# Initial credit of one on four more semaphores (t1_done, t2_done, hm_ready, dbu_ready), with every visible wait on them shifted

A Trainium2 kernel in raw Bass, reviewed for correctness before it was run.

## The reference

~~~python
import numpy as np
import jax
import jax.numpy as jnp
def _softmax(x, axis=-1):
    return jax.nn.softmax(x, axis=axis)
def _gelu(x):
    return jax.nn.gelu(x, approximate=True)
def _silu(x):
    return jax.nn.silu(x)
def _sigmoid(x):
    return jax.nn.sigmoid(x)
def _layernorm(x, axis=-1, eps=1e-05):
    m = jnp.mean(x, axis=axis, keepdims=True)
    v = jnp.var(x, axis=axis, keepdims=True)
    return (x - m) / jnp.sqrt(v + eps)
def _scatter_add(tgt, idx, src, axis=0):
    return tgt.at[idx].add(src)
def _segment_sum(src, seg, n):
    return jax.ops.segment_sum(src, seg, n)
kernel_name = 'mk_decoder_preln_d1_seqx_r4_462381'
def setup_inputs(seed: int=0):
    np.random.seed(seed)
    _w = jnp.asarray
    def _rec_inputs():
        import jax
        import jax.numpy as jnp
        _rk = jax.random.key(seed)
        x = -0.000125 + 0.9999 * jax.random.normal(jax.random.fold_in(_rk, 1), (4, 512, 512), jnp.float32)
        _lenS = 512 - jax.random.randint(jax.random.fold_in(_rk, 7), (4,), 0, max(1, 512 // 4) + 1, jnp.int32)
        _lenS2 = 512 - jax.random.randint(jax.random.fold_in(_rk, 8), (4,), 0, max(1, 512 // 4) + 1, jnp.int32)
        fside_BxS2xS2_0 = -3.05549e-07 + 0.0199987 * jax.random.normal(jax.random.fold_in(_rk, 11), (4, 512, 512), jnp.float32)
        _ctx_1024P = jax.random.normal(jax.random.fold_in(_rk, 12), (4, 16, 256), jnp.float32)
        _ctx_1024c = jax.random.dirichlet(jax.random.fold_in(_rk, 512), 0.3 * jnp.ones((16,), jnp.float32), (4, 512))
        _ctx_1024t = jnp.einsum('bsk,bkd->bsd', _ctx_1024c, _ctx_1024P)
        _ctx_1024t = _ctx_1024t * jax.lax.rsqrt(jnp.mean(jnp.square(_ctx_1024t)) + 1e-12) * 0.953939
        ctx_1024 = 6.82029e-06 + 0.0200006 * (_ctx_1024t + 0.3 * jax.random.normal(jax.random.fold_in(_rk, 612), (4, 512, 256), jnp.float32))
        return (x, fside_BxS2xS2_0, ctx_1024)
    x, fside_BxS2xS2_0, ctx_1024 = _rec_inputs()
    def _L0_attn_setup():
        import jax, jax.numpy as jnp
        import numpy as np
        B_, L_, DM, DI, DS, DTR, DC = (1, 512, 512, 1024, 16, 128, 4)
        key = jax.random.key(seed)
        ks = jax.random.split(key, 8)
        s = lambda k, shape, scale: jax.random.normal(k, shape, jnp.float32) * scale
        inp = {'hidden_states': s(ks[0], (B_, L_, DM), 1.0), 'in_proj_weight': s(ks[1], (2 * DI, DM), DM ** (-0.5)), 'conv1d_weight': s(ks[2], (DI, 1, DC), DC ** (-0.5)), 'x_proj_weight': s(ks[3], (DTR + 2 * DS, DI), DI ** (-0.5)), 'dt_proj_weight': s(ks[4], (DI, DTR), DTR ** (-0.5)), 'out_proj_weight': s(ks[5], (DM, DI), DI ** (-0.5))}
        dt = jnp.exp(jax.random.uniform(ks[6], (DI,), jnp.float32) * (np.log(0.1) - np.log(0.001)) + np.log(0.001))
        dt = jnp.clip(dt, 0.0001, None)
        inp['dt_proj_bias'] = dt + jnp.log(-jnp.expm1(-dt))
        inp['A_log'] = jnp.log(jnp.tile(jnp.arange(1, DS + 1, dtype=jnp.float32), (DI, 1)))
        inp['D'] = jnp.ones((DI,), jnp.float32)
        return inp
    _L0_attn_all = _L0_attn_setup()
    _L0_attn_in = {k: v for k, v in _L0_attn_all.items() if k in ('in_proj_weight', 'conv1d_weight', 'x_proj_weight', 'dt_proj_weight', 'dt_proj_bias', 'A_log', 'D', 'out_proj_weight')}
    del _L0_attn_all
    def _L0_xattn_setup():
        import jax, jax.numpy as jnp
        import numpy as np
        EPS = 1e-06
        QMAX = 127.0
        def _smooth_quant_linear(x, w):
            amax_x = jnp.max(jnp.abs(x), axis=0)
            amax_w = jnp.max(jnp.abs(w), axis=0)
            s = jnp.sqrt(jnp.maximum(amax_x, EPS) / jnp.maximum(amax_w, EPS))
            s = jnp.maximum(s, EPS)
            xs = x / s
            ws = w * s
            x_scale = jnp.maximum(jnp.max(jnp.abs(xs), axis=-1, keepdims=True), EPS) / QMAX
            w_scale = jnp.maximum(jnp.max(jnp.abs(ws), axis=-1, keepdims=True), EPS) / QMAX
            x_q = jnp.clip(jnp.round(xs / x_scale), -QMAX, QMAX)
            w_q = jnp.clip(jnp.round(ws / w_scale), -QMAX, QMAX)
            return x_q @ w_q.T * x_scale * w_scale.T
        def _expert_forward(xe, guw, dw):
            h = _smooth_quant_linear(xe, guw)
            gate, up = jnp.split(h, 2, axis=-1)
            a = jax.nn.silu(gate) * up
            return _smooth_quant_linear(a, dw)
        key = jax.random.key(seed)
        k1, k2, k3 = jax.random.split(key, 3)
        E, T, D, I = (8, 512, 512, 256)
        x = jax.random.normal(k1, (E, T, D), dtype=jnp.float32)
        gate_up_weight = jax.random.normal(k2, (E, 2 * I, D), dtype=jnp.float32) * 0.02
        down_weight = jax.random.normal(k3, (E, D, I), dtype=jnp.float32) * 0.02
        return {'x': x, 'gate_up_weight': gate_up_weight, 'down_weight': down_weight}
    _L0_xattn_all = _L0_xattn_setup()
    _L0_xattn_in = {k: v for k, v in _L0_xattn_all.items() if k in ()}
    del _L0_xattn_all
    def _L0_ffn_setup():
        import jax, jax.numpy as jnp
        import numpy as np
        H = 512
        E = 16
        I = 128
        IS = 512
        TOP_K = 2
        B, S = (1, 512)
        key = jax.random.key(seed)
        ks = jax.random.split(key, 9)
        std = 0.02
        return {'hidden_states': jax.random.normal(ks[0], (B, S, H), dtype=jnp.float32), 'gate_w': jax.random.normal(ks[1], (E, H), dtype=jnp.float32) * std, 'w1': jax.random.normal(ks[2], (E, I, H), dtype=jnp.float32) * std, 'w2': jax.random.normal(ks[3], (E, H, I), dtype=jnp.float32) * std, 'w3': jax.random.normal(ks[4], (E, I, H), dtype=jnp.float32) * std, 'ws_gate': jax.random.normal(ks[5], (IS, H), dtype=jnp.float32) * std, 'ws_up': jax.random.normal(ks[6], (IS, H), dtype=jnp.float32) * std, 'ws_down': jax.random.normal(ks[7], (H, IS), dtype=jnp.float32) * std, 'shared_gate_w': jax.random.normal(ks[8], (1, H), dtype=jnp.float32) * std}
    _L0_ffn_all = _L0_ffn_setup()
    _L0_ffn_in = {k: v for k, v in _L0_ffn_all.items() if k in ('gate_w', 'w1', 'w2', 'w3', 'ws_gate', 'ws_up', 'ws_down', 'shared_gate_w')}
    del _L0_ffn_all
    return {'x': x, 'fside_BxS2xS2_0': fside_BxS2xS2_0, 'ctx_1024': ctx_1024, 'L0_attn_in_proj_weight': _L0_attn_in['in_proj_weight'], 'L0_attn_conv1d_weight': _L0_attn_in['conv1d_weight'], 'L0_attn_x_proj_weight': _L0_attn_in['x_proj_weight'], 'L0_attn_dt_proj_weight': _L0_attn_in['dt_proj_weight'], 'L0_attn_dt_proj_bias': _L0_attn_in['dt_proj_bias'], 'L0_attn_A_log': _L0_attn_in['A_log'], 'L0_attn_D': _L0_attn_in['D'], 'L0_attn_out_proj_weight': _L0_attn_in['out_proj_weight'], 'L0_ffn_gate_w': _L0_ffn_in['gate_w'], 'L0_ffn_w1': _L0_ffn_in['w1'], 'L0_ffn_w2': _L0_ffn_in['w2'], 'L0_ffn_w3': _L0_ffn_in['w3'], 'L0_ffn_ws_gate': _L0_ffn_in['ws_gate'], 'L0_ffn_ws_up': _L0_ffn_in['ws_up'], 'L0_ffn_ws_down': _L0_ffn_in['ws_down'], 'L0_ffn_shared_gate_w': _L0_ffn_in['shared_gate_w']}
def reference(x, fside_BxS2xS2_0, ctx_1024, L0_attn_in_proj_weight, L0_attn_conv1d_weight, L0_attn_x_proj_weight, L0_attn_dt_proj_weight, L0_attn_dt_proj_bias, L0_attn_A_log, L0_attn_D, L0_attn_out_proj_weight, L0_ffn_gate_w, L0_ffn_w1, L0_ffn_w2, L0_ffn_w3, L0_ffn_ws_gate, L0_ffn_ws_up, L0_ffn_ws_down, L0_ffn_shared_gate_w):
    import jax
    import jax.numpy as jnp
    def _L0_attn_ref(hidden_states, in_proj_weight, conv1d_weight, x_proj_weight, dt_proj_weight, dt_proj_bias, A_log, D, out_proj_weight):
        import jax, jax.numpy as jnp
        import numpy as np
        B_, L_, DM, DI, DS, DTR, DC = (1, 512, 512, 1024, 16, 128, 4)
        b, l, dm = hidden_states.shape
        di, ds = A_log.shape
        xz = jnp.einsum('ed,bld->bel', in_proj_weight, hidden_states)
        x, z = (xz[:, :di], xz[:, di:])
        x = jax.lax.conv_general_dilated(x, conv1d_weight, window_strides=(1,), padding=[(DC - 1, 0)], dimension_numbers=('NCH', 'OIH', 'NCH'), feature_group_count=di)
        x = jax.nn.silu(x)
        x_dbl = jnp.einsum('pd,bdl->blp', x_proj_weight, x)
        dt, Bc, Cc = jnp.split(x_dbl, [DTR, DTR + ds], axis=-1)
        delta = jnp.einsum('dr,blr->bld', dt_proj_weight, dt) + dt_proj_bias
        delta = jax.nn.softplus(delta)
        A = -jnp.exp(A_log)
        u = jnp.transpose(x, (0, 2, 1))
        def step(h, inputs):
            d_t, B_t, C_t, u_t = inputs
            dA = jnp.exp(d_t[..., None] * A)
            h = h * dA + (d_t * u_t)[..., None] * B_t[:, None, :]
            y = jnp.einsum('bdn,bn->bd', h, C_t)
            return (h, y)
        h0 = jnp.zeros((b, di, ds), hidden_states.dtype)
        xs = (jnp.swapaxes(delta, 0, 1), jnp.swapaxes(Bc, 0, 1), jnp.swapaxes(Cc, 0, 1), jnp.swapaxes(u, 0, 1))
        _, ys = jax.lax.scan(step, h0, xs)
        y = jnp.swapaxes(ys, 0, 1) + u * D
        y = y * jax.nn.silu(jnp.transpose(z, (0, 2, 1)))
        return jnp.einsum('md,bld->blm', out_proj_weight, y)
    def _L0_xattn_ref(x, gate_up_weight, down_weight):
        import jax, jax.numpy as jnp
        import numpy as np
        EPS = 1e-06
        QMAX = 127.0
        def _smooth_quant_linear(x, w):
            amax_x = jnp.max(jnp.abs(x), axis=0)
            amax_w = jnp.max(jnp.abs(w), axis=0)
            s = jnp.sqrt(jnp.maximum(amax_x, EPS) / jnp.maximum(amax_w, EPS))
            s = jnp.maximum(s, EPS)
            xs = x / s
            ws = w * s
            x_scale = jnp.maximum(jnp.max(jnp.abs(xs), axis=-1, keepdims=True), EPS) / QMAX
            w_scale = jnp.maximum(jnp.max(jnp.abs(ws), axis=-1, keepdims=True), EPS) / QMAX
            x_q = jnp.clip(jnp.round(xs / x_scale), -QMAX, QMAX)
            w_q = jnp.clip(jnp.round(ws / w_scale), -QMAX, QMAX)
            return x_q @ w_q.T * x_scale * w_scale.T
        def _expert_forward(xe, guw, dw):
            h = _smooth_quant_linear(xe, guw)
            gate, up = jnp.split(h, 2, axis=-1)
            a = jax.nn.silu(gate) * up
            return _smooth_quant_linear(a, dw)
        return jax.vmap(_expert_forward)(x, gate_up_weight, down_weight)
    def _L0_ffn_ref(hidden_states, gate_w, w1, w2, w3, ws_gate, ws_up, ws_down, shared_gate_w):
        import jax, jax.numpy as jnp
        import numpy as np
        H = 512
        E = 16
        I = 128
        IS = 512
        TOP_K = 2
        B, S = (1, 512)
        b, s, h = hidden_states.shape
        x = hidden_states.reshape(-1, h)
        T = x.shape[0]
        router_logits = x @ gate_w.T
        routing = jax.nn.softmax(router_logits.astype(jnp.float32), axis=-1)
        topw, sel = jax.lax.top_k(routing, TOP_K)
        topw = topw / jnp.sum(topw, axis=-1, keepdims=True)
        topw = topw.astype(x.dtype)
        combine = jnp.zeros((T, E), dtype=x.dtype).at[jnp.arange(T)[:, None], sel].set(topw)
        hmid = jax.nn.silu(jnp.einsum('th,eih->tei', x, w1)) * jnp.einsum('th,eih->tei', x, w3)
        hmid = hmid * combine[:, :, None]
        moe_out = jnp.einsum('tei,ehi->th', hmid, w2)
        shared = jax.nn.silu(x @ ws_gate.T) * (x @ ws_up.T) @ ws_down.T
        shared = jax.nn.sigmoid(x @ shared_gate_w.T) * shared
        return (moe_out + shared).reshape(b, s, h)
    x = x + _L0_attn_ref(_layernorm(x, axis=-1), L0_attn_in_proj_weight, L0_attn_conv1d_weight, L0_attn_x_proj_weight, L0_attn_dt_proj_weight, L0_attn_dt_proj_bias, L0_attn_A_log, L0_attn_D, L0_attn_out_proj_weight)
    x = x + _L0_xattn_ref(_layernorm(x, axis=-1), fside_BxS2xS2_0, ctx_1024)
    x = x + _L0_ffn_ref(_layernorm(x, axis=-1), L0_ffn_gate_w, L0_ffn_w1, L0_ffn_w2, L0_ffn_w3, L0_ffn_ws_gate, L0_ffn_ws_up, L0_ffn_ws_down, L0_ffn_shared_gate_w)
    return x
_drawn_inputs = setup_inputs
def setup_inputs(seed=0):
    import zlib
    import numpy as np
    out = dict(_drawn_inputs(seed))
    spreads = {'L0_attn_D': (1.0, 0.2)}
    factors = {'L0_ffn_gate_w': 3.908,
     'L0_ffn_w1': 3.723,
     'L0_ffn_w2': 3.655,
     'L0_ffn_w3': 3.647,
     'L0_ffn_shared_gate_w': 38.807,
     'L0_ffn_ws_gate': 2.945,
     'L0_ffn_ws_up': 2.902,
     'L0_ffn_ws_down': 2.892}
    for name, (base, spread) in spreads.items():
        noise = np.random.default_rng([zlib.crc32(name.encode()), seed]).standard_normal(out[name].shape)
        drawn = base * np.exp(spread * noise) if base else spread * noise
        out[name] = jnp.asarray(drawn.astype(out[name].dtype))
    for name, factor in factors.items():
        out[name] = (out[name] * factor).astype(out[name].dtype)
    return out
~~~

## The kernel before

This version passed the check below.

Parts that the change does not touch are left out, as marked.

~~~python
from contextlib import ExitStack
import numpy as np
import concourse.bass as bass
from concourse import mybir
F32 = mybir.dt.float32
BF16 = mybir.dt.bfloat16
U32 = mybir.dt.uint32
ALU = mybir.AluOpType
ACT = mybir.ActivationFunctionType
AX = mybir.AxisListType
P = 128
B = 4
T = 512
D = 512
DI = 1024
NS = 16
DTR = 128
TAPS = 4
INT = 256
NE = 16
NSH = 4
TT = T // P
KD = D // P
NBLK = DI // P
QUARTERS = 4
BLK_Q = NBLK // QUARTERS
EXP_Q = (NE + NSH) // QUARTERS
CN = 2
CHUNKS = NS // CN
CH_Q = BLK_Q * CHUNKS
W_RING = 4
SLOT = [0, 1, 0, 1, 2]
SLOT_USES = [SLOT.count(s) for s in range(3)]
EW = 2 * D + D
EPS_LN = 1e-5
EPS_Q = 1e-6
QMAX = 127.0
MAGIC = 1.5 * 2.0 ** 23
CREDIT = 2
DOWN_CREDIT = EXP_Q
ITEMS = ([("xi", m) for m in range(8)] + [("z", 0), ("z", 1), ("bc", 0), ("dt", 0), ("z", 2), ("z", 3)]
         + [("dl", j) for j in range(8)] + [("z", m) for m in range(4, 8)])
W_ITEMS = [it for it in ITEMS if it[0] in ("xi", "z")]
W_USES = len(W_ITEMS) + NBLK
PHASES = [("g", 0), ("u", 0)]
for _i in range(1, EXP_Q):
    PHASES += [("g", _i), ("u", _i), ("d", _i - 1)]
PHASES += [("d", EXP_Q - 1)]
TH_ORDER = [("xi", m) for m in range(8)] + [("z", m) for m in range(8)]
LINKS = {}
LINKS.update({"A": 42, "LN": 8, "X0": 41, "X1": 31, "G": 24})
def build(nc, x, w_in, conv_w, xp_w, dt_w, dt_b, a_log, d_skip, out_w, gu_w, gu_wT, dn_w, dn_wT, gate_w,
          exp_w, out):
    with ExitStack() as ctx:
        def sb(name, shape, dt=F32):
            return ctx.enter_context(nc.sbuf_tensor(name, shape, dt))
        def sem(name):
            return ctx.enter_context(nc.semaphore(name))
        bc_dram = nc.dram_tensor("bc_dram", (2 * NS, T), F32, kind="Internal").ap()
        comb_dram = nc.dram_tensor("comb_dram", (NE + 1, T), F32, kind="Internal").ap()
        ident = sb("ident", [P, P])
        identb = sb("identb", [P, P], BF16)
        ones = sb("ones", [P, P])
        zerob = sb("zerob", [P, P], BF16)
        magic = sb("magic", [P, 1])
        halfpow = sb("halfpow", [P, 2, TT])
        iota = sb("iota", [P, NE])
        A_sb = sb("A_sb", [P, NBLK, NS])
# ... lines 69 to 82 left out
        BB = sb("BB", [P, NS, T])
        CB = sb("CB", [P, NS, T])
# ... lines 85 to 87 left out
        hm = sb("hm", [P, 2, T])
        st = sb("st", [P, TT, 6])
        mv = sb("mv", [P, TT, 2])
        rstd = sb("rstd", [P, TT])
        col = sb("col", [P, 8, 4])
        rr = sb("rr", [P, 3, 2 * TT])
        dtT = hm[:, 0, :]
        bcS = hm[0:2 * NS, 1, :]
# ... lines 96 to 122 left out
        bank = [ctx.enter_context(nc.psum_tensor(f"bank{i}", [P, 512], F32)) for i in range(8)]
        bankb = [t[:, :].bitcast(BF16) for t in bank]
        acc = bank[0:4]
        G, U = bank[4], bank[5]
        Y = [bank[6], bank[7]]
        S = {n: sem(n) for n in (
            "const_in zero_done ident_done const_done a_exp x_in x_res var_ready rstd_ready xn_ready tr_done xT_ready a_ps "
            "xpad_ready conv_done th_ready u_ready z_ready bc_ready bc_out dt_ready delta_ready "
            "du_ready dbu_ready da_ready scan_done prod_done hs_ready nsum_done y_done "
            "g_done u_done eth_ready t1_done t2_done hm_ready down_done moe_done fin_done out_done "
            "o_used xw_in xc_ps s_arg s_pow diag_ready sbc_ps rinv_ready wdiag_ready mg_ready wsc_ps "
            "wsc_ready q_ready qT_ps qT_ready lin_ps h_ready hth_ready a_ready x3_ready lg_ps ex_arg "
# ... lines 135 to 137 left out
        bcast = [sem(f"bcast{i}") for i in range(4)]
        def wait(eng, name, value):
            s = S[name] if isinstance(name, str) else name
            if not isinstance(value, int) or value > 0:
                eng.wait_ge(s, value)
        class Chain:
            def __init__(self, eng, name, base):
                self.eng, self.sem, self.base, self.n = eng, S[name], base, 0
            def mark(self, ins):
                self.n += 1
                ins.then_inc(self.sem, 1)
            def wait(self):
                self.eng.wait_ge(self.sem, self.base + self.n)
            def __call__(self, ins):
                self.mark(ins)
                self.wait()
        block = ctx.enter_context(nc.Block())
        @block.sync
        def _(sp):
# ... lines 157 to 161 left out
            def weight(b, n, src):
                m = n - W_RING
                if m < 0:
                    wait(sp, "o_used", NBLK * b + m + 1)
                elif m < len(W_ITEMS):
                    sp.wait_ge(S["a_ps"], len(ITEMS) * b + ITEMS.index(W_ITEMS[m]) + 1)
# ... lines 168 to 170 left out
            def load_a(b):
                wait(sp, "tr_done", 3 * b)
                sp.dma_start(xn, batch_x(b)).then_inc(S["x_in"], 16)
                n = 0
# ... lines 175 to 188 left out
            def load_e(be, jj):
                qe = 4 * be + jj
                sp.wait_ge(S["comb_out"], 16 * be + 16)
                prev = [3, 4, 1 + DOWN_CREDIT, 2 + DOWN_CREDIT, 5]
                for i in range(EXP_Q):
                    sp.wait_ge(S["down_done"], EXP_Q * qe + prev[i])
                    if i < EXP_Q - 1:
                        e, row = jj * (EXP_Q - 1) + i, jj * (EXP_Q - 1) + i
                    else:
                        e, row = jj + NE, NE
                    sp.dma_start(ew[:, SLOT[i], :], exp_w[bass.ds(e, 1), :, :].rearrange("o p n -> p (o n)")
                                 ).then_inc(ew_in[SLOT[i]], 16)
                    src = comb_dram[bass.ds(row, 1), :] if i < EXP_Q - 1 else comb_dram[NE:NE + 1, :]
                    sp.dma_start(comb_bc[:, SLOT[i], :], src.rearrange("o t -> (o t)").partition_broadcast(P)
                                 ).then_inc(ew_in[SLOT[i]], 16)
            def load_o(b):
                sp.wait_ge(S["nsum_done"], CREDIT + 4 * CH_Q * (b + 1))
                sp.dma_start(xn, batch_x(b)).then_inc(S["x_res"], 16)
                for k in range(NBLK):
# ... lines 208 to 234 left out
        def _(pool):
            nc.gpsimd.memset(ident[:], 0.0).then_inc(S["zero_done"], 1)
            nc.gpsimd.memset(ones[:], 1.0)
            nc.gpsimd.memset(zerob[:], 0.0)
            nc.gpsimd.memset(magic[:], MAGIC)
            nc.gpsimd.memset(halfpow[:, 0, :], 0.5)
            nc.gpsimd.memset(halfpow[:, 1, :], -0.5).then_inc(S["ident_done"], 1)
            pool.wait_ge(S["zero_done"], 1)
            nc.gpsimd.affine_select(out=ident[:], in_=ident[:], compare_op=ALU.not_equal, fill=1.0, base=0,
                                    pattern=[[-1, P]], channel_multiplier=1).then_inc(S["ident_done"], 1)
            pool.wait_ge(S["ident_done"], 2)
            nc.gpsimd.tensor_copy(identb[:], ident[:]).then_inc(S["const_done"], 1)
            nc.gpsimd.iota(iota[:], pattern=[[1, NE]], base=0, channel_multiplier=0,
                           allow_small_or_imprecise_dtypes=True).then_inc(S["const_done"], 1)
            def power(ready, value, dst, src, exponent, done):
                pool.wait_ge(S[ready], value)
                nc.gpsimd.tensor_tensor(dst, src, exponent, ALU.pow).then_inc(S[done], 1)
            def norm(l):
                power("var_ready", l + 1, rstd[:], mv[:, :, 1], halfpow[:, 1, :], "rstd_ready")
            def step(b, jj, scan, experts):
                q = 4 * b + jj
                qe = 4 * (b - 1) + jj
                if scan:
                    pool.wait_ge(S["delta_ready"], NBLK * (b + 1))
                    pool.wait_ge(S["u_ready"], NBLK * (b + 1))
                    pool.wait_ge(S["a_ps"], len(ITEMS) * (b + 1))
                def chunk(c):
                    jl, s, n0 = c // CHUNKS, c % 2, CN * (c % CHUNKS)
                    if c % CHUNKS == 0:
                        dj = delta[:, bass.ds(jj * BLK_Q + jl, 1), :].rearrange("p o t -> p (o t)")
                        uj = u[:, bass.ds(jj * BLK_Q + jl, 1), :].rearrange("p o t -> p (o t)")
                        wait(pool, "dbu_ready", CH_Q * q + c)
                        nc.gpsimd.tensor_tensor(du[:, 0, :], dj, uj, ALU.mult).then_inc(S["du_ready"], 1)
                        pool.wait_ge(S["du_ready"], BLK_Q * q + jl + 1)
                    pool.wait_ge(bcast[n0 // 4], 32 * (b + 1))
                    pool.wait_ge(S["scan_done"], CREDIT + CH_Q * q + c - 1)
                    nc.gpsimd.tensor_tensor(
                        dBu[:, s, :, :], du[:, 0:1, :].broadcast_to([P, CN, T]),
                        BB[:, n0:n0 + CN, :], ALU.mult).then_inc(S["dbu_ready"], 1)
                def gate(i):
                    prev = [0, 4 - DOWN_CREDIT, 1, 2, 3]
                    pool.wait_ge(S["t2_done"], EXP_Q * qe + i + 1)
                    pool.wait_ge(S["down_done"], DOWN_CREDIT + EXP_Q * qe + prev[i])
                    pool.wait_ge(ew_in[SLOT[i]], 32 * (SLOT_USES[SLOT[i]] * qe + SLOT[:i + 1].count(SLOT[i])))
                    nc.gpsimd.tensor_tensor(hm[:, i % 2, :], etm[:, 1, :], comb_bc[:, SLOT[i], :],
                                            ALU.mult).then_inc(S["hm_ready"], 1)
                for p in range(CH_Q):
                    if scan:
                        chunk(p)
                    if experts and p - 2 >= 0 and ("u", p - 2) and p - 2 < len(PHASES) and PHASES[p - 2][0] == "u":
                        gate(PHASES[p - 2][1])
            def softplus(b):
                for m in range(NBLK):
                    pool.wait_ge(S["sp_inv_ready"], NBLK * b + m + 1)
                    nc.gpsimd.tensor_tensor(delta[:, m, :], delta[:, m, :], sp_ln[m % 2], ALU.add
                                            ).then_inc(S["sum_ready"], 1)
                    pool.wait_ge(S["sum_ready"], NBLK * b + m + 1)
                    pool.wait_ge(S["sp_err_ready"], NBLK * b + m + 1)
                    nc.gpsimd.tensor_tensor(delta[:, m, :], delta[:, m, :], sp_err[m % 2], ALU.subtract
                                            ).then_inc(S["delta_ready"], 1)
            def batch_tail(b):
                norm(3 * b + 1)
                for layer in range(2):
                    power("s_arg", 2 * b + layer + 1, col[:, 4, 0:(KD, 2)[layer]], col[:, 3, 0:(KD, 2)[layer]],
                          halfpow[:, 0, 0:(KD, 2)[layer]], "s_pow")
                norm(3 * b + 2)
            norm(0)
            softplus(0)
            with pool.Fori(0, QUARTERS) as jj:
                step(0, jj, True, False)
            batch_tail(0)
            with pool.Fori(1, B) as b:
                norm(3 * b)
                softplus(b)
                with pool.Fori(0, QUARTERS) as jj:
                    step(b, jj, True, True)
                batch_tail(b)
            with pool.Fori(0, QUARTERS) as jj:
                step(B, jj, False, True)
        @block.scalar
        def _(sc):
            sc.wait_ge(S["const_in"], 16 * 7)
            nc.scalar.activation(A_sb[:], A_sb[:], ACT.Exp).then_inc(S["a_exp"], 1)
            def stage_a(b):
                sc.wait_ge(S["tr_done"], 3 * b + 1)
                for k in range(2):
                    nc.scalar.copy(xT[:, k, :], acc[k][:, :]).then_inc(S["xT_ready"], 1)
                def tanh_x(m):
                    r = m
                    sc.wait_ge(S["conv_done"], NBLK * b + m + 1)
                    if r >= 2:
                        sc.wait_ge(S["u_ready"], NBLK * b + r - 1)
                    nc.scalar.activation(etm[:, r % 2, :], u[:, m, :], ACT.Tanh).then_inc(S["th_ready"], 1)
                for n, (kind, m) in enumerate(ITEMS):
                    sc.wait_ge(S["a_ps"], len(ITEMS) * b + n + 1)
                    ps = bank[4 + n % 4]
                    if kind == "xi":
                        if m >= 2:
                            sc.wait_ge(S["conv_done"], NBLK * b + m - 1)
                        nc.scalar.copy(xpad[:, m % 2, TAPS - 1:TAPS - 1 + T], ps[:, :]).then_inc(S["xpad_ready"], 1)
                        if m >= 1:
                            tanh_x(m - 1)
                    elif kind == "z":
                        if m == 0:
                            tanh_x(NBLK - 1)
                            sc.wait_ge(S["u_ready"], NBLK * b + NBLK - 1)
                        elif m == 1:
                            sc.wait_ge(S["u_ready"], NBLK * b + NBLK)
                        else:
                            sc.wait_ge(S["z_ready"], NBLK * b + m - 1)
                        nc.scalar.activation(etm[:, m % 2, :], ps[:, :], ACT.Tanh, scale=0.5
                                             ).then_inc(S["th_ready"], 1)
# ... lines 347 to 350 left out
                    else:
                        s = m % 2
                        if m < 2:
                            sc.wait_ge(S["conv_done"], NBLK * (b + 1))
                        else:
                            sc.wait_ge(S["delta_ready"], NBLK * b + m - 1)
                        nc.scalar.activation(sp_e[s], ps[:, :], ACT.Abs, bias=dtb[:, m:m + 1]
                                             ).then_inc(S["linkSP"], 1)
                        sc.wait_ge(S["linkSP"], 2 * (NBLK * b + m) + 1)
                        nc.scalar.activation(sp_e[s], sp_e[s], ACT.Exp, scale=-1.0).then_inc(S["sp_e_ready"], 1)
                        sc.wait_ge(S["sp_e_ready"], NBLK * b + m + 1)
                        nc.scalar.activation(sp_ln[s], sp_e[s], ACT.Ln, bias=ones[:, 0:1]).then_inc(S["linkSP"], 1)
                        nc.scalar.activation(delta[:, m, :], ps[:, :], ACT.Relu, bias=dtb[:, m:m + 1]
                                             ).then_inc(S["relu_ready"], 1)
                        sc.wait_ge(S["linkSP"], 2 * (NBLK * b + m) + 2)
                        nc.scalar.activation(sp_inv[s], sp_ln[s], ACT.Exp, scale=-1.0
                                             ).then_inc(S["sp_inv_ready"], 1)
            def step(b, jj, scan, experts):
                q = 4 * b + jj
                qe = 4 * (b - 1) + jj
                if scan:
                    sc.wait_ge(S["delta_ready"], NBLK * (b + 1))
                def chunk(c):
                    jl, s, n0 = c // CHUNKS, c % 2, CN * (c % CHUNKS)
                    dj = delta[:, bass.ds(jj * BLK_Q + jl, 1), 1:T].rearrange("p o t -> p (o t)")
                    sc.wait_ge(S["scan_done"], CREDIT + CH_Q * q + c - 1)
                    for i in range(CN):
                        a = A_sb[:, bass.ds(jj * BLK_Q + jl, 1), n0 + i:n0 + i + 1].rearrange("p o n -> p (o n)")
                        ins = nc.scalar.activation(dA[:, s, i, 1:T], dj, ACT.Exp, scale=a)
                    ins.then_inc(S["da_ready"], 1)
                def tanh_g(i):
                    sc.wait_ge(S["g_done"], EXP_Q * qe + i + 1)
                    sc.wait_ge(S["t1_done"], EXP_Q * qe + i)
                    nc.scalar.activation(etm[:, 0, :], G[:, :], ACT.Tanh, scale=0.5).then_inc(S["eth_ready"], 1)
                for p in range(CH_Q):
                    if scan:
                        chunk(p)
                    if experts and p >= 1 and p - 1 < len(PHASES) and PHASES[p - 1][0] == "g":
                        tanh_g(PHASES[p - 1][1])
            def quant(b, layer, src_x, src_w):
                r = 2 * b + layer
                sc.wait_ge(S["rinv_ready"], r + 1)
                for i in range(2 * TT):
                    src = (src_x if i < TT else src_w)[:, i % TT, :]
                    nc.scalar.activation(src, src, ACT.Identity, scale=rr[:, 2, i:i + 1], bias=magic[:, 0:1]
                                         ).then_inc(S["mg_ready"], 1)
                sc.wait_ge(S["wsc_ps"], r + 1)
                nc.scalar.copy(wsc, bank[6][:, :]).then_inc(S["wsc_ready"], 1)
            def batch_tail(b):
                quant(b, 0, xn, guw)
                for t in range(TT):
                    sc.wait_ge(S["h_ready"], TT * b + t + 1)
                    nc.scalar.activation(hth[:, t, :], xn[:, t, 0:INT], ACT.Tanh, scale=0.5
                                         ).then_inc(S["hth_ready"], 1)
                quant(b, 1, act, dnw)
                sc.wait_ge(S["tr_done"], 3 * b + 3)
                for k in range(KD):
                    nc.scalar.copy(x3T[:, k, :], acc[k][:, :]).then_inc(S["x3_ready"], 1)
                sc.wait_ge(S["ex_arg"], b + 1)
                nc.scalar.activation(pr[:, 0, :, :], pr[:, 0, :, :], ACT.Exp)
                nc.scalar.activation(gm[:, 3, :], lg[:, :, NE], ACT.Exp, scale=-1.0).then_inc(S["ex_ready"], 1)
                sc.wait_ge(S["comb_ps"], b + 1)
                nc.scalar.copy(cT, bank[5][0:NE + 1, :]).then_inc(S["cT_ready"], 1)
            stage_a(0)
            with sc.Fori(0, QUARTERS) as jj:
                step(0, jj, True, False)
            batch_tail(0)
            with sc.Fori(1, B) as b:
                stage_a(b)
                with sc.Fori(0, QUARTERS) as jj:
                    step(b, jj, True, True)
                batch_tail(b)
            with sc.Fori(0, QUARTERS) as jj:
                step(B, jj, False, True)
        @block.vector
        def _(ve):
            V = nc.vector
            V.memset(st[:], 0.0).then_inc(S["scan_done"], CREDIT)
            V.memset(rstd[:], 0.0).then_inc(S["nsum_done"], CREDIT)
            V.memset(col[:], 0.0).then_inc(S["y_done"], CREDIT)
            V.memset(rr[:], 0.0).then_inc(S["down_done"], DOWN_CREDIT)
            ve.wait_ge(S["const_in"], 16 * 7)
            V.tensor_scalar(cw[:], cw[:], 0.5, None, ALU.mult).then_inc(S["init"], 1)
            ve.wait_ge(S["a_exp"], 1)
            V.tensor_scalar(A_sb[:], A_sb[:], -1.0, None, ALU.mult).then_inc(S["init"], 1)
            ve.wait_ge(S["init"], 2)
            ve.wait_ge(S["const_done"], 2)
            def carrier():
                V.memset(rr[:, 0, 0:1], 0.0)
            def norm(l, src):
                link = Chain(ve, "linkLN", LINKS["LN"] * l)
                for t in range(TT):
                    link.mark(V.bn_stats(st[:, t, :], src[:, t, :]))
                link.wait()
                carrier()
                for t in range(TT):
                    link.mark(V.bn_aggr(mv[:, t, :], st[:, t, :]))
                link.wait()
                V.tensor_scalar(mv[:, :, 1], mv[:, :, 1], EPS_LN, None, ALU.add).then_inc(S["var_ready"], 1)
                ve.wait_ge(S["rstd_ready"], l + 1)
                ve.wait_ge(S["var_ready"], l + 1)
                for t in range(TT):
                    V.tensor_scalar(xn[:, t, :], src[:, t, :], mv[:, t, 0:1], rstd[:, t:t + 1],
                                    ALU.subtract, ALU.mult).then_inc(S["xn_ready"], 1)
                assert link.n == LINKS["LN"], ("LN", link.n)
            def stage_a(b):
                link = Chain(ve, "linkA", LINKS["A"] * b)
                ve.wait_ge(S["x_in"], 16 * (b + 1))
                norm(3 * b, xn)
                link(V.memset(xpad[:, :, 0:TAPS - 1], 0.0))
# ... lines 461 to 483 left out
                    s = m % 2
                    ve.wait_ge(S["sp_e_ready"], NBLK * b + m + 1)
                    link(V.tensor_scalar(sp_err[s], sp_e[s], 1.0, -1.0, ALU.add, ALU.add))
                    link(V.tensor_tensor(sp_err[s], sp_err[s], sp_e[s], ALU.subtract))
                    ve.wait_ge(S["sp_inv_ready"], NBLK * b + m + 1)
                    V.tensor_tensor(sp_err[s], sp_err[s], sp_inv[s], ALU.mult).then_inc(S["sp_err_ready"], 1)
                for n, (kind, m) in enumerate(ITEMS):
                    if kind == "xi":
                        conv(m)
                        if m >= 1:
                            silu_x(m - 1)
                    elif kind == "z":
                        if m == 0:
                            silu_x(NBLK - 1)
                        silu_z(m, n)
                    elif kind == "dl":
                        softplus(m)
                ve.wait_ge(S["delta_ready"], NBLK * (b + 1))
                link.mark(V.memset(dA[:, :, :, 0:1], 0.0))
                assert link.n == LINKS["A"], ("A", link.n)
            def step(b, jj, scan, experts):
                q = 4 * b + jj
                qe = 4 * (b - 1) + jj
                if scan:
                    ve.wait_ge(S["linkA"], LINKS["A"] * (b + 1))
                def scan_chunk(c):
                    s = c % 2
                    ve.wait_ge(S["da_ready"], CH_Q * q + c + 1)
                    ve.wait_ge(S["dbu_ready"], CH_Q * q + c + 1)
                    ve.wait_ge(S["nsum_done"], CREDIT + CH_Q * q + c - 1)
                    V.tensor_tensor_scan(h[:, s, :, :].rearrange("p n t -> p (n t)"),
                                         dA[:, s, :, :].rearrange("p n t -> p (n t)"),
                                         dBu[:, s, :, :].rearrange("p n t -> p (n t)"),
                                         0.0, ALU.mult, ALU.add).then_inc(S["scan_done"], 1)
                def product(c):
                    s, n0 = c % 2, CN * (c % CHUNKS)
                    ve.wait_ge(S["scan_done"], CREDIT + CH_Q * q + c + 1)
                    ve.wait_ge(bcast[n0 // 4], 32 * (b + 1))
                    V.tensor_tensor(h[:, s, :, :], h[:, s, :, :], CB[:, n0:n0 + CN, :], ALU.mult
                                    ).then_inc(S["prod_done"], 1)
                def pair_sum(c):
                    s = c % 2
                    ve.wait_ge(S["prod_done"], CH_Q * q + c + 1)
                    V.tensor_tensor(h[:, s, 0, :], h[:, s, 0, :], h[:, s, 1, :], ALU.add
                                    ).then_inc(S["hs_ready"], 1)
                def gated(jl):
                    ujl = u[:, bass.ds(jj * BLK_Q + jl, 1), :].rearrange("p o t -> p (o t)")
                    zjl = zg[:, bass.ds(jj * BLK_Q + jl, 1), :].rearrange("p o t -> p (o t)")
                    djl = dsk[:, bass.ds(jj * BLK_Q + jl, 1)]
                    ve.wait_ge(S["nsum_done"], CREDIT + CH_Q * q + CHUNKS * (jl + 1))
                    V.scalar_tensor_tensor(out=ujl, in0=ujl, scalar=djl, in1=Y[jl][:, :], op0=ALU.mult,
                                           op1=ALU.add).then_inc(S["linkS"], 1)
                    ve.wait_ge(S["linkS"], BLK_Q * q + jl + 1)
                    V.scalar_tensor_tensor(out=zjl, in0=ujl, scalar=0.5, in1=zjl, op0=ALU.mult, op1=ALU.mult
                                           ).then_inc(S["y_done"], 1)
                def expert_gate(i):
                    ve.wait_ge(S["eth_ready"], EXP_Q * qe + i + 1)
                    ve.wait_ge(S["hm_ready"], EXP_Q * qe + i)
                    V.scalar_tensor_tensor(out=etm[:, 1, :], in0=etm[:, 0, :], scalar=1.0, in1=G[:, :],
                                           op0=ALU.add, op1=ALU.mult).then_inc(S["t1_done"], 1)
                def expert_up(i):
                    ve.wait_ge(S["u_done"], EXP_Q * qe + i + 1)
                    ve.wait_ge(S["t1_done"], EXP_Q * qe + i + 1)
                    V.tensor_tensor(etm[:, 1, :], etm[:, 1, :], U[:, :], ALU.mult).then_inc(S["t2_done"], 1)
                for p in range(CH_Q + 1):
                    if scan:
                        if p < CH_Q:
                            scan_chunk(p)
                        if p >= 1:
                            pair_sum(p - 1)
                        if p < CH_Q:
                            product(p)
                        if p == CHUNKS + 1:
                            gated(0)
                        if p == CH_Q:
                            gated(1)
                    if experts:
                        if 2 <= p < len(PHASES) + 2 and PHASES[p - 2][0] == "g":
                            expert_gate(PHASES[p - 2][1])
                        if 2 <= p < len(PHASES) + 2 and PHASES[p - 2][0] == "u":
                            expert_up(PHASES[p - 2][1])
            def finish(be):
                ve.wait_ge(S["moe_done"], be + 1)
                for t in range(TT):
                    V.tensor_tensor(x2[:, t, :], x2[:, t, :], acc[t][:, :], ALU.add).then_inc(S["fin_done"], 1)
            def quant(b, layer, src_x, src_w, wT, width, skip):
                r = 2 * b + layer
                kt = width // P
                link = Chain(ve, "linkX", (LINKS["X0"] + LINKS["X1"]) * b + (LINKS["X0"] if layer else 0))
                ve.wait_ge(S["xw_in"], 64 * (b + 1))
                for k in range(kt):
# ... lines 575 to 592 left out
                for src, row, r0 in ((src_w, bank[4], TT), (src_x, bank[5], 0)):
                    for t in range(TT):
                        link(V.tensor_tensor(src[:, t, :], src[:, t, :], row[:, 0:width], ALU.mult))
                    for t in range(TT):
                        link(V.tensor_reduce(rr[:, 0, r0 + t:r0 + t + 1], src[:, t, :], AX.X, ALU.max,
                                             apply_absolute_value=True))
                link(V.tensor_scalar(rr[:, 1, :], rr[:, 0, :], EPS_Q, 1.0 / QMAX, ALU.max, ALU.mult))
                V.reciprocal(rr[:, 2, :], rr[:, 1, :]).then_inc(S["rinv_ready"], 1)
                for t in range(TT):
                    ins = V.tensor_scalar(dg[:, t, :], ident[:], rr[:, 1, TT + t:TT + t + 1], None, ALU.mult)
                    if t < TT - 1:
                        link(ins)
# ... lines 605 to 619 left out
            def batch_tail(b):
                ve.wait_ge(S["o_used"], NBLK * (b + 1))
                ve.wait_ge(S["x_res"], 16 * (b + 1))
                wait(ve, "out_done", 16 * b)
                for t in range(TT):
                    V.tensor_tensor(x2[:, t, :], xn[:, t, :], acc[t][:, :], ALU.add).then_inc(S["linkO"], 1)
# ... lines 626 to 629 left out
                for t in range(TT):
                    ve.wait_ge(S["lin_ps"], TT * 2 * b + t + 1)
                    V.scalar_tensor_tensor(out=xn[:, t, :], in0=bank[4 + t][:, :], scalar=rr[:, 1, t:t + 1], in1=wsc,
                                           op0=ALU.mult, op1=ALU.mult).then_inc(S["h_ready"], 1)
                for t in range(TT):
# ... lines 635 to 642 left out
                for t in range(TT):
                    ve.wait_ge(S["lin_ps"], TT * 2 * b + TT + t + 1)
                    V.scalar_tensor_tensor(out=xn[:, t, :], in0=bank[4 + t][:, :], scalar=rr[:, 1, t:t + 1], in1=wsc,
                                           op0=ALU.mult, op1=ALU.mult).then_inc(S["linkO"], 1)
                    ve.wait_ge(S["linkO"], TT * 4 * b + 2 * TT + t + 1)
# ... lines 648 to 662 left out
                link.mark(V.tensor_tensor(pr[:, 0, :, :], pr[:, 0, :, :], rows(gm[:, 2, :]), ALU.mult))
                link.wait()
                carrier()
                for t in range(TT):
                    link.mark(V.max(top[:, t, :], pr[:, 0, t, :]))
                link.wait()
                carrier()
                for t in range(TT):
                    link.mark(V.max_index(topi[:, t, :], top[:, t, :], pr[:, 0, t, :]))
                link.wait()
                link(V.tensor_copy(topf[:, 0, :, :], topi[:, :, 0:2]))
                link(V.tensor_tensor(gm[:, 4, :], top[:, :, 0], top[:, :, 1], ALU.add))
# ... lines 675 to 702 left out
        def _(pe):
# ... lines 704 to 712 left out
            def stage_a(b):
# ... lines 714 to 722 left out
                for n, (kind, m) in enumerate(ITEMS):
# ... lines 724 to 726 left out
                    else:
                        wait(pe, "cT_ready", b)
                    if kind in ("xi", "z"):
                        pe.wait_ge(w_in_s[used % W_RING], 16 * (W_USES // W_RING * b + used // W_RING + 1))
# ... lines 731 to 735 left out
                        continue
                    if kind == "bc":
                        pe.wait_ge(S["u_ready"], NBLK * (b + 1))
                        for k in range(NBLK):
                            ins = mm(ps[0:2 * NS, :], xpw[:, k, DTR:DTR + 2 * NS], u[:, k, :],
                                     start=(k == 0), stop=(k == NBLK - 1))
                    elif kind == "dt":
                        for k in range(NBLK):
                            ins = mm(ps[:, :], xpw[:, k, 0:DTR], u[:, k, :], start=(k == 0), stop=(k == NBLK - 1))
                    else:
                        pe.wait_ge(S["dt_ready"], b + 1)
                        ins = mm(ps[:, :], dtw[:, m * P:(m + 1) * P], dtT, start=True, stop=True)
                    ins.then_inc(S["a_ps"], 1)
                pe.wait_ge(S["z_ready"], NBLK * (b + 1))
            def step(b, jj, scan, experts):
                q = 4 * b + jj
                qe = 4 * (b - 1) + jj
                def nsum(c):
                    jl, s = c // CHUNKS, c % 2
                    pe.wait_ge(S["hs_ready"], CH_Q * q + c + 1)
                    if c % CHUNKS == 0:
                        pe.wait_ge(S["y_done"], CREDIT + BLK_Q * q + jl - 1)
                    mm(Y[jl][:, :], ident[:], h[:, s, 0, :], start=(c % CHUNKS == 0),
                       stop=(c % CHUNKS == CHUNKS - 1)).then_inc(S["nsum_done"], 1)
                def phase(kind, i):
                    sl = SLOT[i]
                    if kind == "g":
                        pe.wait_ge(ew_in[sl], 32 * (SLOT_USES[sl] * qe + SLOT[:i + 1].count(sl)))
                        pe.wait_ge(S["t1_done"], EXP_Q * qe + i)
                    if kind == "u":
                        pe.wait_ge(S["t2_done"], EXP_Q * qe + i)
                    if kind in "gu":
                        o = 0 if kind == "g" else D
                        for k in range(KD):
                            ins = mm((G if kind == "g" else U)[:, :], ew[:, sl, o + k * P:o + (k + 1) * P], x3T[:, k, :],
                                     start=(k == 0), stop=(k == KD - 1))
                        ins.then_inc(S["g_done" if kind == "g" else "u_done"], 1)
                    else:
                        pe.wait_ge(S["hm_ready"], EXP_Q * qe + i + 1)
                        for t in range(TT):
                            ins = mm(acc[t][:, :], hm[:, i % 2, t * P:(t + 1) * P], ew[:, sl, 2 * D:3 * D],
                                     start=False, stop=False, skip_group_check=True)
                        ins.then_inc(S["down_done"], 1)
                for p in range(CH_Q):
                    if experts and p < len(PHASES):
                        phase(*PHASES[p])
                    if scan:
                        nsum(p)
            def experts_begin(b):
                pe.wait_ge(S["x3_ready"], KD * b)
                pe.wait_ge(S["cT_ready"], b)
                for t in range(TT):
                    mm(acc[t][:, :], zerob[:], zeros4,
                       start=True, stop=False, skip_group_check=True)
            def experts_end():
                for t in range(TT):
                    ins = mm(acc[t][:, :], zerob[:], zeros4, start=False, stop=True, skip_group_check=True)
                ins.then_inc(S["moe_done"], 1)
            zeros4 = zerob[:, 0:P].rearrange("p (o c) -> p o c", o=1).broadcast_to([P, 4, P])
            def linear(b, layer, width):
                r = 2 * b + layer
                kt = width // P
                pe.wait_ge(S["diag_ready"], r + 1)
                for dst, d0 in ((bank[4], 0), (bank[5], 4)):
                    for k in range(kt):
                        ins = mm(dst[:, k * P:(k + 1) * P], ones[:], dg[:, d0 + k, :], start=True, stop=True)
                ins.then_inc(S["sbc_ps"], 1)
# ... lines 803 to 821 left out
            def batch_tail(b):
                wait(pe, "fin_done", TT * b)
                pe.wait_ge(S["y_done"], CREDIT + NBLK * (b + 1))
                for k in range(NBLK):
# ... lines 826 to 865 left out
def kernel(**a):
# ... lines 867 to 902 left out
    for name, v in arrays.items():
        arrays[name] = np.ascontiguousarray(v)
        args[name] = nc.dram_tensor(f"in_{name}", v.shape, F32, kind="ExternalInput").ap()
    out = nc.dram_tensor("out_0", (B, T, D), F32, kind="ExternalOutput").ap()
# ... lines 907 to 910 left out
~~~

## The change

The change extends the kernel's start-up credit scheme to the expert-pipeline and dBu semaphores. Vector raises each of `t1_done`, `t2_done`, `hm_ready` and `dbu_ready` by `ONE` on a small memset, and each wait on them is raised by the same amount. Waits inside the dynamic loops then never test for zero. Several now ask for the same value as a neighbouring wait, for example `g_done` and `t1_done` in `tanh_g`.

~~~diff
--- before.py
+++ after.py
@@ -36,8 +36,9 @@
 EPS_Q = 1e-6
 QMAX = 127.0
 MAGIC = 1.5 * 2.0 ** 23
 CREDIT = 2
+ONE = 1
 DOWN_CREDIT = EXP_Q
 ITEMS = ([("xi", m) for m in range(8)] + [("z", 0), ("z", 1), ("bc", 0), ("dt", 0), ("z", 2), ("z", 3)]
          + [("dl", j) for j in range(8)] + [("z", m) for m in range(4, 8)])
 W_ITEMS = [it for it in ITEMS if it[0] in ("xi", "z")]
@@ -262,9 +263,9 @@
                     jl, s, n0 = c // CHUNKS, c % 2, CN * (c % CHUNKS)
                     if c % CHUNKS == 0:
                         dj = delta[:, bass.ds(jj * BLK_Q + jl, 1), :].rearrange("p o t -> p (o t)")
                         uj = u[:, bass.ds(jj * BLK_Q + jl, 1), :].rearrange("p o t -> p (o t)")
-                        wait(pool, "dbu_ready", CH_Q * q + c)
+                        pool.wait_ge(S["dbu_ready"], ONE + CH_Q * q + c)
                         nc.gpsimd.tensor_tensor(du[:, 0, :], dj, uj, ALU.mult).then_inc(S["du_ready"], 1)
                         pool.wait_ge(S["du_ready"], BLK_Q * q + jl + 1)
                     pool.wait_ge(bcast[n0 // 4], 32 * (b + 1))
                     pool.wait_ge(S["scan_done"], CREDIT + CH_Q * q + c - 1)
@@ -272,9 +273,9 @@
                         dBu[:, s, :, :], du[:, 0:1, :].broadcast_to([P, CN, T]),
                         BB[:, n0:n0 + CN, :], ALU.mult).then_inc(S["dbu_ready"], 1)
                 def gate(i):
                     prev = [0, 4 - DOWN_CREDIT, 1, 2, 3]
-                    pool.wait_ge(S["t2_done"], EXP_Q * qe + i + 1)
+                    pool.wait_ge(S["t2_done"], ONE + EXP_Q * qe + i + 1)
                     pool.wait_ge(S["down_done"], DOWN_CREDIT + EXP_Q * qe + prev[i])
                     pool.wait_ge(ew_in[SLOT[i]], 32 * (SLOT_USES[SLOT[i]] * qe + SLOT[:i + 1].count(SLOT[i])))
                     nc.gpsimd.tensor_tensor(hm[:, i % 2, :], etm[:, 1, :], comb_bc[:, SLOT[i], :],
                                             ALU.mult).then_inc(S["hm_ready"], 1)
@@ -379,9 +380,9 @@
                         ins = nc.scalar.activation(dA[:, s, i, 1:T], dj, ACT.Exp, scale=a)
                     ins.then_inc(S["da_ready"], 1)
                 def tanh_g(i):
                     sc.wait_ge(S["g_done"], EXP_Q * qe + i + 1)
-                    sc.wait_ge(S["t1_done"], EXP_Q * qe + i)
+                    sc.wait_ge(S["t1_done"], ONE + EXP_Q * qe + i)
                     nc.scalar.activation(etm[:, 0, :], G[:, :], ACT.Tanh, scale=0.5).then_inc(S["eth_ready"], 1)
                 for p in range(CH_Q):
                     if scan:
                         chunk(p)
@@ -428,8 +429,12 @@
             V.memset(st[:], 0.0).then_inc(S["scan_done"], CREDIT)
             V.memset(rstd[:], 0.0).then_inc(S["nsum_done"], CREDIT)
             V.memset(col[:], 0.0).then_inc(S["y_done"], CREDIT)
             V.memset(rr[:], 0.0).then_inc(S["down_done"], DOWN_CREDIT)
+            V.memset(mv[:], 0.0).then_inc(S["t1_done"], ONE)
+            V.memset(st[:, :, 0], 0.0).then_inc(S["t2_done"], ONE)
+            V.memset(rr[:, 0, :], 0.0).then_inc(S["hm_ready"], ONE)
+            V.memset(rr[:, 1, :], 0.0).then_inc(S["dbu_ready"], ONE)
             ve.wait_ge(S["const_in"], 16 * 7)
             V.tensor_scalar(cw[:], cw[:], 0.5, None, ALU.mult).then_inc(S["init"], 1)
             ve.wait_ge(S["a_exp"], 1)
             V.tensor_scalar(A_sb[:], A_sb[:], -1.0, None, ALU.mult).then_inc(S["init"], 1)
@@ -508,9 +513,9 @@
                     ve.wait_ge(S["linkA"], LINKS["A"] * (b + 1))
                 def scan_chunk(c):
                     s = c % 2
                     ve.wait_ge(S["da_ready"], CH_Q * q + c + 1)
-                    ve.wait_ge(S["dbu_ready"], CH_Q * q + c + 1)
+                    ve.wait_ge(S["dbu_ready"], ONE + CH_Q * q + c + 1)
                     ve.wait_ge(S["nsum_done"], CREDIT + CH_Q * q + c - 1)
                     V.tensor_tensor_scan(h[:, s, :, :].rearrange("p n t -> p (n t)"),
                                          dA[:, s, :, :].rearrange("p n t -> p (n t)"),
                                          dBu[:, s, :, :].rearrange("p n t -> p (n t)"),
@@ -537,14 +542,14 @@
                     V.scalar_tensor_tensor(out=zjl, in0=ujl, scalar=0.5, in1=zjl, op0=ALU.mult, op1=ALU.mult
                                            ).then_inc(S["y_done"], 1)
                 def expert_gate(i):
                     ve.wait_ge(S["eth_ready"], EXP_Q * qe + i + 1)
-                    ve.wait_ge(S["hm_ready"], EXP_Q * qe + i)
+                    ve.wait_ge(S["hm_ready"], ONE + EXP_Q * qe + i)
                     V.scalar_tensor_tensor(out=etm[:, 1, :], in0=etm[:, 0, :], scalar=1.0, in1=G[:, :],
                                            op0=ALU.add, op1=ALU.mult).then_inc(S["t1_done"], 1)
                 def expert_up(i):
                     ve.wait_ge(S["u_done"], EXP_Q * qe + i + 1)
-                    ve.wait_ge(S["t1_done"], EXP_Q * qe + i + 1)
+                    ve.wait_ge(S["t1_done"], ONE + EXP_Q * qe + i + 1)
                     V.tensor_tensor(etm[:, 1, :], etm[:, 1, :], U[:, :], ALU.mult).then_inc(S["t2_done"], 1)
                 for p in range(CH_Q + 1):
                     if scan:
                         if p < CH_Q:
@@ -760,19 +765,19 @@
                 def phase(kind, i):
                     sl = SLOT[i]
                     if kind == "g":
                         pe.wait_ge(ew_in[sl], 32 * (SLOT_USES[sl] * qe + SLOT[:i + 1].count(sl)))
-                        pe.wait_ge(S["t1_done"], EXP_Q * qe + i)
+                        pe.wait_ge(S["t1_done"], ONE + EXP_Q * qe + i)
                     if kind == "u":
-                        pe.wait_ge(S["t2_done"], EXP_Q * qe + i)
+                        pe.wait_ge(S["t2_done"], ONE + EXP_Q * qe + i)
                     if kind in "gu":
                         o = 0 if kind == "g" else D
                         for k in range(KD):
                             ins = mm((G if kind == "g" else U)[:, :], ew[:, sl, o + k * P:o + (k + 1) * P], x3T[:, k, :],
                                      start=(k == 0), stop=(k == KD - 1))
                         ins.then_inc(S["g_done" if kind == "g" else "u_done"], 1)
                     else:
-                        pe.wait_ge(S["hm_ready"], EXP_Q * qe + i + 1)
+                        pe.wait_ge(S["hm_ready"], ONE + EXP_Q * qe + i + 1)
                         for t in range(TT):
                             ins = mm(acc[t][:, :], hm[:, i % 2, t * P:(t + 1) * P], ew[:, sl, 2 * D:3 * D],
                                      start=False, stop=False, skip_group_check=True)
                         ins.then_inc(S["down_done"], 1)
~~~

## The check

The check is the build for the chip, then a run in the instruction-level simulator with its race detector on. The run must end, and the outputs must be finite and agree with the reference within bounds. The ways it can end:

A. it passes
B. a data race: two accesses to the same memory (SBUF, PSUM or DRAM) that nothing orders, a PSUM bank conflict among them
C. a semaphore race: a wait that different increments can meet, or an increment or clear that is not ordered with a wait and can change what the wait sees
D. deadlock or hang: instructions wait on each other for ever, whether the build finds the cycle, the simulator stops, or the run times out
E. NaN or inf turns up in an output or on the way
F. wrong values: finite, but they differ from the reference by more than the check allows
G. a read of memory that was never written or still holds another tile's data, or an access out of bounds
H. the build refuses the kernel: no space, an operand or instruction that the hardware rules do not allow, or a check of the builder such as low-precision accumulation
I. the chip stops the program with an error

## The review, before the run

**Constants.** `CH_Q` = 16, `EXP_Q` = 5, `CHUNKS` = 8. The risk lies in the shifted counts, the new increments, and the memory that the new memsets write.

**`t1_done`.** Vector raises it once at start and once per `expert_gate`. All three visible waits move by one: `tanh_g` (`ONE + EXP_Q * qe + i`), `expert_up` (`... + i + 1`) and the PE "g" phase. At qe=0, i=0 the first `tanh_g` and the first "g" phase wait for 1. Only the credit can supply it, because `expert_gate(0)` needs `eth_ready` first. Safe.

**`t2_done`.** All increments come from Vector. The pool `gate` wait and the PE "u" wait are both shifted. `gate(0)` waits for 2, which is the credit plus `expert_up(0)`. Safe.

**`hm_ready`.** Vector gives the credit and Pool gives the rest. Pool's first increment follows its wait on `t2_done` >= 2, which comes from a Vector instruction issued after the credit. The credit therefore cannot be confused with a gate. `expert_gate` and the PE "d" phase are shifted. `nsum_done` and `down_done` already mix a Vector credit with PE increments in the same way.

**`dbu_ready`.** Vector gives the credit and Pool the rest. Pool's first `du` write waits for `ONE + 0`, so every Pool increment follows the credit. `scan_chunk(0)` waits for 2, the credit plus chunk 0. The `du` write at c=8 waits for 9, the credit plus eight chunks. The final count is 257. No semaphore race and no deadlock found.

**Left-out parts.** `dtT` and `bcS` alias `hm`, so a hidden stage-A wait could name `hm_ready`. None is visible. The stage-A writes of `hm` follow `a_ps`, which PE raises after its down phases, so they are ordered without it.

**Loop expressions.** `ONE + CH_Q * q + c` has the same form as the existing `CREDIT + CH_Q * q + c - 1`. The build should accept it.

**Numerics and initialisation.** `mv`, `st` and `rr` are rewritten before use, so the zeros never reach an output. `st[:, :, 0]` and `rr[:, 0, :]` are ordinary strided views like `mv[:, :, 1]`.

**Memory written by the new memsets.** This is the place that deserves the least trust. The four original memsets write four different tensors: `st`, `rstd`, `col`, `rr`. `V.memset(mv[:], 0.0)` also has a tensor to itself. The other three do not:
- `V.memset(st[:, :, 0], 0.0)` overlaps `V.memset(st[:], 0.0)`.
- `V.memset(rr[:, 0, :], 0.0)` and `V.memset(rr[:, 1, :], 0.0)` overlap `V.memset(rr[:], 0.0)`.

All eight run back to back on Vector. The first wait in that stream is `ve.wait_ge(S["const_in"], 16 * 7)`, after them all, and it concerns other increments. The first Vector wait that proves the earlier memsets complete is on `init`, later still. The overlapping pairs have only program order between them.

The Trainium skill's VectorE page says that the pipeline drain between operations is not a data-visibility fence, and it measures same-engine read-after-write going stale. For write-after-write of the same zero the value cannot differ. The question is whether the race detector accepts engine order.

The passing code gives a hint. Pool waits on its own `dbu_ready` before overwriting `du`, although only its own earlier instructions read `du`. Vector waits on its own links nearly everywhere. The repeated `carrier()` writes to `rr[:, 0, 0:1]` always have an intervening wait on a later Vector instruction. No visible Vector pair in the old code overlaps without a wait. PE accumulates into one bank without waits, but that is matmul accumulation order.

Later users are covered. `bn_stats`, `bn_aggr` and the carriers come after `ve.wait_ge(S["init"], 2)`, and Pool reads `mv` after `var_ready`.

The control counts look right. The unordered same-engine overlaps are the one suspicion that no line closes.

Chances: A 41, B 51, C 3, D 2, E 0, F 1, G 0, H 2, I 0.

Forecast: B

## The result

The version failed with a data race.

~~~text
RaceCondition: Single-core race (core 0)
WRITE(st) without proper synchronization with prior op WRITE(st) which is DVE instruction #1, but this WRITE is only synchronized with DVE instructions through #0.
Prior Instruction I-2215 : DVE Memset out=[dt.float32@st_set:[[24, 128], [1, 24]]] mode=Const constant=0  update:S[scan_done]+=2
Current Instruction I-2220 : DVE Memset out=[dt.float32@st_set:[[24, 128], [6, 4]]] mode=Const constant=0  update:S[t2_done]++1
~~~

## The repair

A later version passed the same check. Against the failing version:

~~~diff
--- before.py
+++ after.py
@@ -420,26 +420,22 @@
                 stage_a(b)
                 with sc.Fori(0, QUARTERS) as jj:
                     step(b, jj, True, True)
                 batch_tail(b)
             with sc.Fori(0, QUARTERS) as jj:
                 step(B, jj, False, True)
         @block.vector
         def _(ve):
             V = nc.vector
-            V.memset(st[:], 0.0).then_inc(S["scan_done"], CREDIT)
-            V.memset(rstd[:], 0.0).then_inc(S["nsum_done"], CREDIT)
-            V.memset(col[:], 0.0).then_inc(S["y_done"], CREDIT)
-            V.memset(rr[:], 0.0).then_inc(S["down_done"], DOWN_CREDIT)
-            V.memset(mv[:], 0.0).then_inc(S["t1_done"], ONE)
-            V.memset(st[:, :, 0], 0.0).then_inc(S["t2_done"], ONE)
-            V.memset(rr[:, 0, :], 0.0).then_inc(S["hm_ready"], ONE)
-            V.memset(rr[:, 1, :], 0.0).then_inc(S["dbu_ready"], ONE)
+            for i, (free, n) in enumerate((("scan_done", CREDIT), ("nsum_done", CREDIT), ("y_done", CREDIT),
+                                           ("t1_done", ONE), ("t2_done", ONE), ("hm_ready", ONE),
+                                           ("dbu_ready", ONE), ("down_done", DOWN_CREDIT))):
+                V.memset(comb_bc[:, 0, i:i + 1], 0.0).then_inc(S[free], n)
             ve.wait_ge(S["const_in"], 16 * 7)
             V.tensor_scalar(cw[:], cw[:], 0.5, None, ALU.mult).then_inc(S["init"], 1)
             ve.wait_ge(S["a_exp"], 1)
             V.tensor_scalar(A_sb[:], A_sb[:], -1.0, None, ALU.mult).then_inc(S["init"], 1)
             ve.wait_ge(S["init"], 2)
             ve.wait_ge(S["const_done"], 2)
             def carrier():
                 V.memset(rr[:, 0, 0:1], 0.0)
             def norm(l, src):
~~~

## Why

**The fault.** Three of the four new start-up memsets reuse tensors that earlier start-up memsets have just written, with no wait between them. The pair that the tool names is:

- `V.memset(st[:], 0.0).then_inc(S["scan_done"], CREDIT)`
- `V.memset(st[:, :, 0], 0.0).then_inc(S["t2_done"], ONE)`

The first writes all 24 elements per partition of `st` (shape `[P, TT, 6]`, with TT = 4). The second writes every sixth of them, the pattern `[6, 4]` in the message. Every byte of the second write lies inside the first.

**How the message comes about.** The Vector stream opens with eight memsets in a row. In code order they write `st`, `rstd`, `col`, `rr`, `mv`, `st[:, :, 0]`, `rr[:, 0, :]` and `rr[:, 1, :]`. Instructions I-2215 and I-2220 are five apart, which fits the first and sixth of these. Their updates, `S[scan_done]+=2` and `S[t2_done]++1`, confirm it.

Vector's first wait is `ve.wait_ge(S["const_in"], 16 * 7)`, which stands after all eight. At the sixth memset, Vector has therefore waited for nothing. The tool says this as "only synchronized with DVE instructions through #0", while the earlier write is "DVE instruction #1". Program order on Vector does not count as ordering here.

The old code did not trip this check. Its four memsets wrote four different tensors, so no pair overlapped.

`rr[:, 0, :]` and `rr[:, 1, :]` overlap `rr[:]` in the same way and stand before the same first wait. By the same rule they would be reported too, but the run stopped at the `st` pair, so this is not shown. `V.memset(mv[:], 0.0)` has a tensor to itself and plays no part.

**The repair.** One loop replaces all eight memsets with `V.memset(comb_bc[:, 0, i:i + 1], 0.0).then_inc(S[free], n)`. The index `i` runs from 0 to 7, so each memset writes its own column and no two share a byte. This cures the hazard. It neither adds a wait nor hides the overlap; the second write to the same bytes no longer exists.

Moving the writes to `comb_bc` creates a new pair that the printed code shows: the sync engine later loads that slot by DMA, since `SLOT[0]` is 0. Before the first load, `load_e` runs `sp.wait_ge(S["down_done"], EXP_Q * qe + prev[i])`, which asks for 3 at qe = 0, i = 0. The repair issues the `down_done` credit of 5 last of the eight. That wait is met only after the eighth memset, and so covers the whole run of columns. It also waits on `comb_out` first, so whether placing `down_done` last was needed is not shown.

**What the repair leaves alone.** Every wait raised by `ONE` is the same in the failing and passing versions. The shifted counts in Pool, Scalar, Vector and PE therefore have nothing to do with the failure. The passing run also shows that no reader needed the zeros in `st`, `rstd`, `col`, `rr` or `mv`.

**Not settled.** The evidence does not show whether keeping the old targets and adding a wait before the sixth memset would also have passed (not run).

## On a chip

Harm to the result is unlikely: both writes of each overlapping pair store 0.0, so either order leaves the same bytes, and the passing run without those zeros shows that nothing needed them. The Trainium skill's VectorE page says that the drain between Vector operations is not a data-visibility fence, but what it measures is read-after-write, so a write-after-write with differing values is not settled by anything shown.

## The review in hindsight

The forecast was right, and it named the pair that the tool reported: "`V.memset(st[:, :, 0], 0.0)` overlaps `V.memset(st[:], 0.0)`." The deciding step was to leave the counts, which all closed, and compare the targets of the eight memsets. It then found that Vector's first wait stands after them all and that "The overlapping pairs have only program order between them."

The review rightly saw that two writes of zero cannot change a value, and it kept that apart from whether the detector accepts engine order. Its evidence on that point came from the passing code: Pool waits on its own `dbu_ready` before overwriting `du`, and Vector waits on its own links nearly everywhere.

It left 41 on A because that evidence concerns habits of the code and not a write-after-write rule. Nothing printed before the run stated the rule outright. The concern over a hidden `hm_ready` wait did not materialise: the repair changes none of the hidden parts, and that version passes.

## What to carry to other kernels

When an instruction is added only to carry a semaphore increment, check what it writes as carefully as what it counts. Here the race detector objected to two Vector writes of the same bytes with no wait between them, even though both write the same zero. Give each carrier its own bytes, and if a later writer reuses them, check which wait orders that writer after every one of the carriers.
